# A change to a kernel

A Trainium2 kernel in Tile for eight cores. Each change is traced through the code before it is run; then its result is given, and at the end why.

## The inputs

From the reference program:

~~~python
kernel_name = 'mk_seq_postln_d1_jaxref_r4_4009cc'
~~~

The reference program's inputs, by name, type and shape, before any split over the cores:

~~~text
L0_attn_x: bfloat16 [2, 4096, 256]
L0_attn_sin: bfloat16 [1024, 16]
L0_attn_cos: bfloat16 [1024, 16]
L0_attn_decay: bfloat16 [16, 2, 1]
L0_attn_Wq: bfloat16 [256, 256]
L0_attn_Wv: bfloat16 [256, 256]
L0_attn_Wo: bfloat16 [256, 256]
L0_attn_Wg: bfloat16 [256, 256]
L0_attn_ln_g: bfloat16 [256]
L0_attn_ln_b: bfloat16 [256]
L0_ffn_gate_W: bfloat16 [256, 8]
L0_ffn_W1: bfloat16 [8, 256, 512]
L0_ffn_b1: bfloat16 [8, 512]
L0_ffn_W2: bfloat16 [8, 512, 256]
L0_ffn_b2: bfloat16 [8, 256]
~~~

## The kernel

This version passes the check below.

~~~python
import itertools
import numpy as np
import ml_dtypes
import concourse.bass as bass
import concourse.libnrt as libnrt
import concourse.replica_groups as rgroups
from concourse import mybir
F = mybir.dt.float32
B = mybir.dt.bfloat16
I32 = mybir.dt.int32
U32 = mybir.dt.uint32
ACT = mybir.ActivationFunctionType
ALU = mybir.AluOpType
AX = mybir.AxisListType
C = 56
CP = 64
CH = [2, 2, 2, 2]
EPS = 1e-5
_A = [("id", 128), ("hm", 32), ("bit", 7), ("one", 1), ("e8", 8)]
_B = [("dg", 128), ("off", 128), ("tri", 128), ("io", 64), ("id2", 128)]
def _offsets(spec):
    o, n = {}, 0
    for k, w in spec:
        o[k] = slice(n, n + w)
        n += w
    return o, n
def _tables():
    p = np.arange(128)
    v = {
        "id": np.eye(128),
        "hm": np.stack([(j * 8 + p // 16)[:, None] == np.arange(16)[None] for j in range(2)], 1).reshape(128, 32),
        "bit": np.stack([((127 - p) >> b) & 1 for b in range(7)], 1),
        "one": np.full((128, 1), 1.0 / 256),
        "e8": np.tile(np.arange(8), (128, 1)),
        "dg": np.eye(128) - 1.0 / 256,
        "off": np.full((128, 128), -1.0 / 256),
        "tri": p[:, None] < p[None, :],
        "io": np.tile(np.where(np.arange(64) < C, np.arange(64) + 1, 300), (128, 1)),
        "id2": 2 * np.eye(128),
    }
    return [np.concatenate([np.asarray(v[k], np.float32) for k, _ in s], 1).astype(ml_dtypes.bfloat16) for s in (_A, _B)]
def _carry_masks():
    m = np.zeros((8, 128, 3, 8), np.float32)
    for r in range(8):
        for k in range(3):
            s = r % 4 - 1 - k
            if s >= 0:
                m[r, :, k, (r // 4) * 4 + s] = 1.0
    return m.reshape(8, 128 * 24)
def _phys(arm, r):
    return libnrt.logical_to_physical_core_id(arm.logical - arm.logical % 8 + r, arm.node_id_4)
def _mask(arm, s, r):
    return rgroups.get_dma_mask_from_physical(_phys(arm, s), _phys(arm, r))
def input_shard_spec():
    return {"L0_attn_x": ("core_a", ("core_b", "hbm"), None)}
def kernel(tc, ins, outs):
    nc = tc.nc
    V, S, G, T = nc.vector, nc.scalar, nc.gpsimd, nc.tensor
    x = ins["L0_attn_x"]
    out = outs[0]
    pid = nc.gpsimd.partition_id()
    ta, tb = _tables()
    ca_d = nc.inline_tensor(ta)
    cb_d = nc.inline_tensor(tb)
    msk_d = nc.inline_tensor(_carry_masks())
    (oa, na), (ob_, nb_) = _offsets(_A), _offsets(_B)
    N8 = len(CH)
    with tc.sbuf_pool(name="sb", bufs=1) as sb, tc.sbuf_pool(name="wk", bufs=3) as wk, \
            tc.psum_pool(name="ps", bufs=2) as ps:
        eall = sb.tile([128, 8, 2], F, name="eall")
        every = sb.tile([128, 8, 8 * 256], B, name="every")
        xt = sb.tile([128, 8, 256], B, name="xt")
        csa = sb.tile([128, na], B, name="csa")
        csb = sb.tile([128, nb_], B, name="csb")
        K = {k: csa[:, s] for k, s in oa.items()}
        K.update({k: csb[:, s] for k, s in ob_.items()})
        dec = sb.tile([128, 32], B, name="dec")
        wr = {n: sb.tile([128, 2, 256], B, name="r" + n) for n in ("Wv", "Wq", "Wg", "Wo")}
        rows = sb.tile([36, 128], B, name="rows")
        gw = sb.tile([128, 2, 8], B, name="gw")
        b2r = sb.tile([64, 256], B, name="b2r")
        cmask = sb.tile([128, 3, 8], F, name="cmask")
        W1 = sb.tile([128, 8, 2, 512], B, name="W1")
        W2 = sb.tile([128, 8, 4, 256], B, name="W2")
        def wload(eng, n):
            eng.dma_start(wr[n][:], ins["L0_attn_" + n][:].rearrange("(k p) d -> p k d", p=128))
        nc.sync.dma_start(dec[:], ins["L0_attn_decay"][:].rearrange("h a b -> (h a b)").unsqueeze(0).to_broadcast([128, 32]))
        nc.scalar.dma_start(csa[:], ca_d[:])
        nc.sync.dma_start(xt[:, 0:4], x[0, 0:512, :].rearrange("(b p) d -> p b d", p=128))
        nc.scalar.dma_start(xt[:, 4:8], x[0, 512:1024, :].rearrange("(b p) d -> p b d", p=128))
        wload(nc.sync, "Wv")
        wload(nc.scalar, "Wq")
        wload(nc.sync, "Wg")
        nc.scalar.dma_start(csb[:], cb_d[:])
        wload(nc.sync, "Wo")
        nc.sync.dma_start(rows[0:32], ins["L0_ffn_b1"][:].rearrange("e (c p) -> (e c) p", p=128))
        nc.sync.dma_start(rows[32:34], ins["L0_attn_ln_g"][:].rearrange("(c p) -> c p", p=128))
        nc.sync.dma_start(rows[34:36], ins["L0_attn_ln_b"][:].rearrange("(c p) -> c p", p=128))
        nc.sync.dma_start(gw[:], ins["L0_ffn_gate_W"][:].rearrange("(k p) e -> p k e", p=128))
        ident = K["id"]
        E = mybir.EngineType
        sbt = lambda n, shp, dt=F: sb.tile(shp, dt, name=n)
        mh, warm, wz = sbt("mh", [128, 1]), sbt("warm", [128, 1]), sbt("wz", [128, 512], B)
        sq, fb, R, Q = sbt("sq", [128, 10, 16]), sbt("fb", [128, 7, 16]), sbt("R", [128, 4, 16]), sbt("Q", [128, 8, 16])
        Pb, zb = sbt("Pb", [128, 8, 16], B), sbt("zb", [128, 2, 16], B)
        lamc, lk, tmp16, eloc = sbt("lamc", [128, 2]), sbt("lk", [128, 2]), sbt("tmp16", [128, 2, 16]), sbt("eloc", [128, 2])
        tl, tk = sbt("tl", [128, 2, 16]), sbt("tk", [128, 2, 16])
        coef, cols, gb, nb1 = sbt("coef", [128, 2, 8]), sbt("cols", [128, 36]), sbt("gb", [128, 4]), sbt("nb1", [128, 32])
        WoG, WoB, Ig = (sbt(n, [128, 2, 264], B) for n in ("WoG", "WoB", "Ig"))
        ones, gsn, e8 = sbt("ones", [128, 128], B), sbt("gsn", [128, 8]), sbt("e8", [128, 8])
        xT = sbt("xT", [128, 2, 1024], B)
        wT = {n: sbt("t" + n, [128, 2, 256], B) for n in ("Wv", "Wq", "Wg")}
        most = sbt("most", [128, 1])
        mall = sbt("mall", [128, 8, 1])
        every2 = nc.dram_tensor("every2", [N8, 8, 128, 512], B)
        one1, cnt = sbt("one1", [128, 1], B), sbt("cnt", [1, 64])
        st = sbt("st", [128, 2, 1024])
        carry = sbt("carry", [128, 2])
        hTs = [sbt("hT%d" % i, [128, 4, 2, CP], B) for i in range(8)]
        hm = K["hm"].rearrange("p (j h) -> p j h", j=2)
        bits = K["bit"].unsqueeze(2).to_broadcast([128, 7, 16])
        lam0 = dec[:].rearrange("p (h a) -> p h a", a=2)[:, :, 1]
        def bank(tag, shp, dt=F):
            return ps.tile(shp, dt, name=tag, bufs=3 if tag == "fa" else 1 if tag == "po" else 2)
        def rsq(o, v, shp):
            V.tensor_scalar(o, v, EPS, None, ALU.add)
            G.tensor_tensor(o, o, mh[:].to_broadcast(shp), ALU.pow)
        def cp(eng, dst, src):
            if eng is S:
                S.copy(dst, src)
            else:
                eng.tensor_copy(dst, src)
        def transposes(dst, srcs, eng, tag):
            p = bank(tag, [128, 4, 128], B)
            for i, s_ in enumerate(srcs):
                T.transpose(p[:, i], s_, ident)
            cp(eng, dst, p[:, 0:len(srcs)])
        def wtrans(n, eng, tag):
            transposes(wT[n][:].rearrange("p k (c q) -> p k c q", q=128).rearrange("p k c q -> p (k c) q"),
                       [wr[n][:, c, k * 128:k * 128 + 128] for k in range(2) for c in range(2)], eng, tag)
        def transposes2(b0, eng, tag):
            p = bank(tag, [128, 2, 2, 128], B)
            for k in range(2):
                for b in range(2):
                    T.transpose(p[:, k, b], xt[:, b0 + b, k * 128:k * 128 + 128], ident)
            cp(eng, xT[:, :, b0 * 128:b0 * 128 + 256], p[:].rearrange("p k b q -> p k (b q)"))
        with tc.collective(replica_groups=[list(range(8))], shared_outs=[eall[:], every[:], mall[:], every2[:]], sems=8) as cc:
          with tc.manual_schedule(engines={E.PE, E.DVE, E.Activation, E.Pool, E.SP}):
            V.memset(wz[:], 0.0)
            G.memset(warm[:], 0.0)
            S.activation(warm[:], warm[:], ACT.Tanh)
            pw = bank("ph", [128, 512])
            for _ in range(8):
                T.matmul(pw[:], wz[:, 0:128], wz[:], start=True, stop=True)
            G.memset(b2r[:], 0.0)
            G.dma_start(cmask[:].rearrange("p a b -> p (a b)"), msk_d[bass.ds(pid, 1), :].rearrange("o (p c) -> (o p) c", p=128))
            for b in range(2):
                nc.sync.dma_start(b2r[b * 32:b * 32 + 8], ins["L0_ffn_b2"][:])
            G.memset(mh[:], -0.5)
            G.memset(ones[:], -1.0)
            G.memset(one1[:], 1.0)
            G.memset(most[:], 0.0)
            G.memset(Ig[:], 0.0)
            for h in hTs:
                G.memset(h[:, :, :, C:], 0.0)
            V.tensor_tensor(sq[:, 1], lam0, lam0, ALU.mult)
            V.tensor_copy(sq[:, 0], lam0)
            V.memset(Q[:, 7], 1.0)
            for b in range(1, 4):
                V.tensor_tensor(sq[:, b + 1], sq[:, b], sq[:, b], ALU.mult)
            V.scalar_tensor_tensor(fb[:, 0:4], sq[:, 0:4], 1.0, bits[:, 0:4], ALU.subtract, ALU.mult)
            V.tensor_tensor(sq[:, 5], sq[:, 4], sq[:, 4], ALU.mult)
            V.tensor_scalar(fb[:, 0:4], fb[:, 0:4], 1.0, None, ALU.add)
            V.tensor_tensor(sq[:, 6], sq[:, 5], sq[:, 5], ALU.mult)
            V.tensor_tensor(R[:, 0:2], fb[:, 0:2], fb[:, 2:4], ALU.mult)
            V.tensor_tensor(sq[:, 7], sq[:, 6], sq[:, 6], ALU.mult)
            V.scalar_tensor_tensor(fb[:, 4:7], sq[:, 4:7], 1.0, bits[:, 4:7], ALU.subtract, ALU.mult)
            V.tensor_tensor(sq[:, 8], sq[:, 7], sq[:, 7], ALU.mult)
            V.tensor_copy(Q[:, 6], sq[:, 7])
            V.tensor_scalar(fb[:, 4:7], fb[:, 4:7], 1.0, None, ALU.add)
            V.tensor_tensor(sq[:, 9], sq[:, 8], sq[:, 8], ALU.mult)
            V.tensor_tensor(Q[:, 4:6], Q[:, 6:8], sq[:, 8].unsqueeze(1).to_broadcast([128, 2, 16]), ALU.mult)
            V.tensor_tensor(R[:, 0:2], R[:, 0:2], fb[:, 4:6], ALU.mult)
            V.tensor_tensor(R[:, 2], R[:, 0], fb[:, 6], ALU.mult)
            V.tensor_tensor(Q[:, 0:4], Q[:, 4:8], sq[:, 9].unsqueeze(1).to_broadcast([128, 4, 16]), ALU.mult)
            V.tensor_tensor(R[:, 3], R[:, 1], R[:, 2], ALU.mult)
            V.tensor_tensor(tl[:], hm, sq[:, 0].unsqueeze(1).to_broadcast([128, 2, 16]), ALU.mult)
            V.tensor_tensor(Pb[:], Q[:], R[:, 3].unsqueeze(1).to_broadcast([128, 8, 16]), ALU.mult)
            transposes2(0, S, "py")
            wtrans("Wv", S, "ph")
            zp = bank("fa", [128, 2, 16])
            for k in range(2):
                for j in range(8):
                    T.matmul(zp[:, k], xt[:, j, k * 128:k * 128 + 128], Pb[:, j], start=j == 0, stop=j == 7)
            V.tensor_copy(zb[:], zp[:])
            wtrans("Wq", S, "py")
            ep = bank("fa", [128, 2, 16])
            for j in range(2):
                for k in range(2):
                    T.matmul(ep[:, j], wT["Wv"][:, k, j * 128:j * 128 + 128], zb[:, k], start=k == 0, stop=k == 1)
            V.tensor_tensor(tmp16[:], ep[:], hm, ALU.mult)
            V.tensor_reduce(eloc[:], tmp16[:], AX.X, ALU.add)
            inc = cc.remote_dma_broadcast_einops(eall[:], eloc[:], remote_sem=cc.sems[0], repeat="R p f -> S p R f")
            cc.wait_inc(cc.sems[0], inc, acquire=[eall[:]])
            wtrans("Wg", S, "ph")
            pc = bank("py", [128, 4, 128], B)
            T.transpose(pc[:, 0, 0:36], rows[:], ident[0:36, 0:36])
            po = bank("ph", [128, 4, 128], B)
            for k in range(2):
                for c in range(2):
                    T.transpose(po[:, k * 2 + c], wr["Wo"][:, c, k * 128:k * 128 + 128], ident)
            V.tensor_reduce(lamc[:], tl[:], AX.X, ALU.add)
            V.tensor_tensor(tk[:], hm, sq[:, 9].unsqueeze(1).to_broadcast([128, 2, 16]), ALU.mult)
            V.tensor_copy(cols[:], pc[:, 0, 0:36])
            V.tensor_reduce(lk[:], tk[:], AX.X, ALU.add)
            V.tensor_scalar(gb[:], cols[:, 32:36], 0.5, None, ALU.mult)
            V.tensor_tensor(lk[:], lk[:], lk[:], ALU.mult)
            for j in range(2):
                V.scalar_tensor_tensor(coef[:, j], cmask[:, 2], lk[:, j:j + 1], cmask[:, 1], ALU.mult, ALU.add)
            for j in range(2):
                V.scalar_tensor_tensor(coef[:, j], coef[:, j], lk[:, j:j + 1], cmask[:, 0], ALU.mult, ALU.add)
            pg = bank("py", [128, 2, 8])
            for k in range(2):
                for c in range(2):
                    T.matmul(pg[:, k], wr["Wo"][:, c, k * 128:k * 128 + 128], gw[:, c], start=c == 0, stop=c == 1)
            def fold(w, o):
                for k in range(2):
                    sc = gb[:, o + k:o + k + 1]
                    S.activation(w[:, k, 0:256], po[:, 2 * k:2 * k + 2].rearrange("p a b -> p (a b)"), ACT.Copy, scale=sc)
                    S.activation(w[:, k, 256:264], pg[:, k], ACT.Copy, scale=sc)
            for k in range(2):
                G.tensor_copy(Ig[:, k, k * 128:k * 128 + 128], ident)
                G.tensor_copy(Ig[:, k, 256:264], gw[:, k])
            G.tensor_scalar(nb1[:], cols[:, 0:32], -1.0, None, ALU.mult)
            G.tensor_copy(e8[:], K["e8"])
            for e, h in enumerate(hTs):
                G.tensor_copy(h[:, :, :, C], cols[:, e * 4:e * 4 + 4].unsqueeze(2).to_broadcast([128, 4, 2]))
            D = [dict() for _ in CH]
            first = [sum(CH[:i]) for i in range(N8)]
            def recv_carry():
                ct = sb.tile([128, 2, 8], F, name="ct")
                V.tensor_tensor(ct[:], eall[:].rearrange("p r j -> p j r"), coef[:], ALU.mult)
                V.tensor_reduce(carry[:], ct[:], AX.X, ALU.add)
                V.tensor_copy(W1[:, 0, 0, 0:2], eall[:, 0])
                for e in range(0, 8, 2):
                    for k in range(2):
                        nc.sync.dma_start(W1[:, e:e + 2, k], ins["L0_ffn_W1"][e:e + 2, k * 128:k * 128 + 128, :].rearrange("e p h -> p e h"))
                    nc.sync.dma_start(W2[:, e:e + 2], ins["L0_ffn_W2"][e:e + 2].rearrange("e (c p) d -> p e c d", p=128))
            def pre(ci):
                d = D[ci]
                NB, b0 = CH[ci], first[ci]
                n = NB * 128
                ts = slice(b0 * 128, b0 * 128 + n)
                tg = ("fa", "ph", "py", "fa")[ci]
                if ci:
                    transposes2(b0, S, tg)
                    yield
                pgt = bank(tg, [128, 2, n])
                for j in range(2):
                    for k in range(2):
                        T.matmul(pgt[:, j], wT["Wg"][:, k, j * 128:j * 128 + 128], xT[:, k, ts], start=k == 0, stop=k == 1)
                g2 = sb.tile([128, 2, n], B, name="g2_%d" % ci)
                th = wk.tile([128, 2, n], B, name="th", bufs=2)
                S.activation(th[:], pgt[:], ACT.Tanh, scale=0.5)
                d["g2"] = g2
                d["cx"] = cx = sb.tile([128, NB, 264], F, name="cx_%d" % ci)
                yield
                V.scalar_tensor_tensor(g2[:], th[:], 1.0, pgt[:], ALU.add, ALU.mult)
                yield
                for b in range(NB):
                    pb = bank(tg, [128, 264])
                    for j in range(2):
                        T.matmul(pb[:], xT[:, j, (b0 + b) * 128:(b0 + b) * 128 + 128], Ig[:, j], start=j == 0, stop=False)
                    for j in range(2):
                        T.matmul(pb[:], g2[:, j, b * 128:b * 128 + 128], WoB[:, j], start=False, stop=j == 1)
                    S.copy(cx[:, b], pb[:])
                    yield
            def front(ci):
                d = D[ci]
                NB, b0 = CH[ci], first[ci]
                n = NB * 128
                ts = slice(b0 * 128, b0 * 128 + n)
                g2, cx = d["g2"], d["cx"]
                def proj(w):
                    p = ps.tile([128, 2, n], F, name="fa", bufs=3)
                    for j in range(2):
                        for k in range(2):
                            T.matmul(p[:, j], wT[w][:, k, j * 128:j * 128 + 128], xT[:, k, ts], start=k == 0, stop=k == 1)
                    return p
                y = wk.tile([128, 2, n], B, name="y", bufs=2)
                z1 = wk.tile([128, 2, n], B, name="z1", bufs=2)
                sy = wk.tile([128, 2, n], B, name="sy", bufs=2)
                pv = proj("Wv")
                for j in range(2):
                    ini = carry[:, j:j + 1] if ci == 0 else st[:, j, b0 * 128 - 1:b0 * 128]
                    V.tensor_tensor_scan(st[:, j, ts], lamc[:, j:j + 1].to_broadcast([128, n]), pv[:, j], ini, ALU.mult, ALU.add)
                yield
                pq = proj("Wq")
                V.tensor_tensor(y[:], pq[:], st[:, :, ts], ALU.mult)
                yield
                pcn = ps.tile([128, 2, n], F, name="fa", bufs=3)
                for j in range(2):
                    for k in range(2):
                        T.matmul(pcn[:, j], K["dg"] if k == j else K["off"], y[:, k], start=k == 0, stop=k == 1)
                S.activation(sy[:], pcn[:], ACT.Square)
                V.tensor_tensor(z1[:], pcn[:], g2[:], ALU.mult)
                yield
                pst = ps.tile([128, NB], F, name="fa", bufs=3)
                for b in range(NB):
                    for j in range(2):
                        T.matmul(pst[:, b:b + 1], sy[:, j, b * 128:b * 128 + 128], K["one"], start=j == 0, stop=j == 1)
                ry = wk.tile([128, NB], F, name="ry")
                rsq(ry[:], pst[:], [128, NB])
                pas = []
                for b in range(NB):
                    pa = ps.tile([128, 264], F, name="fa", bufs=3)
                    for j in range(2):
                        T.matmul(pa[:], z1[:, j, b * 128:b * 128 + 128], WoG[:, j], start=j == 0, stop=j == 1)
                    pas.append(pa)
                yield
                r = wk.tile([128, NB, 264], F, name="r", bufs=2)
                mv = wk.tile([128, NB, 2], F, name="mv")
                lg = wk.tile([128, NB, 8], F, name="lg")
                bst = wk.tile([128, NB, V.BN_STATS_DIM], F, name="bst")
                for b in range(NB):
                    V.scalar_tensor_tensor(r[:, b], pas[b][:], ry[:, b:b + 1], cx[:, b], ALU.mult, ALU.add)
                for b in range(NB):
                    V.bn_stats(bst[:, b], r[:, b, 0:256])
                for b in range(NB):
                    V.bn_aggr(mv[:, b], bst[:, b])
                for b in range(NB):
                    V.scalar_tensor_tensor(lg[:, b], gsn[:], mv[:, b, 0:1], r[:, b, 256:264], ALU.mult, ALU.add)
                r1 = wk.tile([128, NB], F, name="r1")
                rsq(r1[:], mv[:, :, 1], [128, NB])
                m8 = wk.tile([128, NB, 8], F, name="m8")
                i8 = wk.tile([128, NB, 8], U32, name="i8")
                for b in range(NB):
                    V.max(m8[:, b], lg[:, b])
                for b in range(NB):
                    V.max_index(i8[:, b], m8[:, b], lg[:, b])
                ix = wk.tile([128, NB, 2], F, name="ix")
                V.tensor_copy(ix[:], i8[:, :, 0:2])
                M = wk.tile([128, NB, 2, 8], F, name="M")
                V.tensor_tensor(M[:], e8[:].unsqueeze(1).unsqueeze(1).to_broadcast([128, NB, 2, 8]),
                                ix[:].unsqueeze(3).to_broadcast([128, NB, 2, 8]), ALU.is_equal)
                mk = wk.tile([128, NB, 8], B, name="mk")
                V.tensor_tensor(mk[:], M[:, :, 0], M[:, :, 1], ALU.add)
                yield
                prk2 = ps.tile([128, 2, NB, 8], F, name="fa", bufs=3)
                prk = prk2[:, 0]
                T.matmul(prk.rearrange("p a b -> p (a b)"), K["tri"], mk[:].rearrange("p a b -> p (a b)"), start=True, stop=True)
                T.matmul(prk2[0:1, 1].rearrange("p a b -> p (a b)"), one1[:], mk[:].rearrange("p a b -> p (a b)"), start=True, stop=True)
                rkb = wk.tile([128, NB, 8], B, name="rkb")
                V.scalar_tensor_tensor(rkb[:], prk, 1.0, mk[:], ALU.add, ALU.mult)
                S.copy(cnt[:, b0 * 8:(b0 + NB) * 8], prk2[0:1, 1].rearrange("p a b -> p (a b)"))
                nm = wk.tile([128, NB], F, name="nm")
                V.scalar_tensor_tensor(nm[:], mv[:, :, 0], -1.0, r1[:], ALU.mult, ALU.mult)
                x1 = wk.tile([128, NB, 256], B, name="x1", bufs=4)
                for b in range(NB):
                    S.activation(x1[:, b], r[:, b, 0:256], ACT.Identity, bias=nm[:, b:b + 1], scale=r1[:, b:b + 1])
                io = K["io"].unsqueeze(1).to_broadcast([128, 8, CP])
                Sds = []
                for b in range(NB):
                    Sd = wk.tile([128, 8, CP], B, name="Sd")
                    V.tensor_tensor(Sd[:], io, rkb[:, b].unsqueeze(2).to_broadcast([128, 8, CP]), ALU.is_equal)
                    Sds.append(Sd)
                Sw = wk.tile([128, NB, 8, CP], B, name="Sw", bufs=4)
                XS = [wk.tile([128, 8, NB, C], B, name="XS%d" % k) for k in range(2)]
                ST = wk.tile([128, NB, 4, 128], B, name="ST", bufs=4)
                d.update(x1=x1, XS=XS, ST=ST)
                yield
                for b in range(NB):
                    Sd = Sds[b]
                    for k in range(2):
                        px = ps.tile([128, 8, C], F, name="fa", bufs=3)
                        T.matmul(px[:], x1[:, b, k * 128:k * 128 + 128], Sd[:, :, 0:C], start=True, stop=True)
                        cp(S if k else V, XS[k][:, :, b], px[:])
                    yield
                bc8 = lambda a: a.unsqueeze(2).to_broadcast([128, NB, 8])
                d8 = wk.tile([128, NB, 8], F, name="d8")
                V.tensor_tensor(d8[:], m8[:], m8[:, :, 0:1].to_broadcast([128, NB, 8]), ALU.subtract)
                V.tensor_tensor(d8[:], d8[:], bc8(r1[:]), ALU.mult)
                ex = wk.tile([128, NB, 8], F, name="ex")
                S.activation(ex[:], d8[:], ACT.Exp)
                Z = wk.tile([128, NB], F, name="Z")
                V.tensor_reduce(Z[:], ex[:], AX.X, ALU.add)
                den = wk.tile([128, NB], F, name="den")
                V.scalar_tensor_tensor(den[:], Z[:], 1e-8, ex[:, :, 0], ALU.mult, ALU.add)
                V.tensor_tensor(den[:], den[:], ex[:, :, 1], ALU.add)
                V.reciprocal(den[:], den[:])
                w12 = wk.tile([128, NB, 2], F, name="w12")
                V.tensor_tensor(w12[:], ex[:, :, 0:2], den[:].unsqueeze(2).to_broadcast([128, NB, 2]), ALU.mult)
                V.tensor_tensor(M[:], M[:], w12[:].unsqueeze(3).to_broadcast([128, NB, 2, 8]), ALU.mult)
                cw = wk.tile([128, NB, 8], F, name="cw")
                V.tensor_tensor(cw[:], M[:, :, 0], M[:, :, 1], ALU.add)
                for b in range(NB):
                    G.tensor_tensor(Sw[:, b], Sds[b][:], cw[:, b].unsqueeze(2).to_broadcast([128, 8, CP]), ALU.mult)
                G.tensor_copy(Sw[:, :, :, C], cw[:])
                cwb = wk.tile([128, NB, 32], B, name="cwb", bufs=4)
                G.memset(cwb[:], 0.0)
                G.tensor_copy(cwb[:, :, 0:8], cw[:])
                co = wk.tile([128, NB, 8], B, name="co", bufs=4)
                G.tensor_scalar(co[:], rkb[:], float(C), None, ALU.is_gt)
                G.tensor_tensor(co[:], co[:], cw[:], ALU.mult)
                d.update(Sw=Sw, cwb=cwb, co=co)
                yield
            def scatter(ci):
                d, NB = D[ci], CH[ci]
                ST, Sw, cwb = d["ST"], d["Sw"], d["cwb"]
                for b in range(NB):
                    transposes(ST[:, b], [Sw[:, b, 2 * q:2 * q + 2].rearrange("p a b -> p (a b)") for q in range(4)], S, "fa")
                    yield
                pct = ps.tile([32 * NB, 128], B, name="fa", bufs=3)
                T.transpose(pct[:], cwb[:].rearrange("p a b -> p (a b)"), ident)
                d["cwT"] = wk.tile([32 * NB, 128], B, name="cwT", bufs=4)
                S.copy(d["cwT"][:], pct[:])
                yield
            def first_layer(ci, e):
                d, NB = D[ci], CH[ci]
                if e == 0:
                    d["ye"] = wk.tile([128, 4, NB, 256], B, name="ye", bufs=4)
                w = NB * C
                ph = ps.tile([128, 4, w], F, name="ph")
                for c in range(4):
                    for k in range(2):
                        T.matmul(ph[:, c], W1[:, e, k, c * 128:c * 128 + 128], d["XS"][k][:, e].rearrange("p a b -> p (a b)"), start=k == 0, stop=k == 1)
                V.tensor_tensor(hTs[e][:, :, 0:NB, 0:C], ph[:].rearrange("p c (b s) -> p c b s", s=C),
                                nb1[:, e * 4:e * 4 + 4].unsqueeze(2).unsqueeze(3).to_broadcast([128, 4, NB, C]), ALU.max)
            def second_layer(ci, q, blocks, eng):
                d = D[ci]
                n = len(blocks)
                py = ps.tile([128, n, 256], F, name="py")
                for b in blocks:
                    for c in range(4):
                        for i in range(2):
                            T.matmul(py[i * 64:i * 64 + 64, b - blocks[0]], hTs[2 * q + i][:, c, b], W2[:, 2 * q + i, c], start=c == 0, stop=c == 3)
                cp(eng, d["ye"][:, q, blocks[0]:blocks[0] + n], py[:])
            def combine(ci, blocks, tag, dst=None):
                d = D[ci]
                n, g0 = len(blocks), first[ci] + blocks[0]
                last = n < CH[ci]
                if dst is not None:
                    ob = dst
                elif ci < 2:
                    ob = wk.tile([128, n, 256], B, name="ob")[:]
                    d["ob"] = ob
                else:
                    ob = every[:, 0, g0 * 256:(g0 + n) * 256].rearrange("p (b d) -> p b d", d=256)
                mv2 = wk.tile([128, n, 2], F, name="mv2")
                po2 = bank(tag, [128, n, 256])
                for k, b in enumerate(blocks):
                    T.matmul(po2[:, k], K["id2"], d["x1"][:, b], start=True, stop=False)
                    T.matmul(po2[:, k], d["cwT"][b * 32:b * 32 + 32], b2r[b * 32:b * 32 + 32], start=False, stop=False)
                    for q in range(4):
                        T.matmul(po2[:, k], d["ST"][:, b, q], d["ye"][:, q, b], start=False, stop=q == 3)
                    bst = wk.tile([128, V.BN_STATS_DIM], F, name="bst2")
                    V.bn_stats(bst[:], po2[:, k])
                    V.bn_aggr(mv2[:, k], bst[:])
                    yield
                r2 = wk.tile([128, n], F, name="r2")
                rsq(r2[:], mv2[:, :, 1], [128, n])
                yield
                if last:
                    V.tensor_scalar(ob[:, 0, :], po2[:, 0], mv2[:, 0, 0:1], r2[:, 0:1], ALU.subtract, ALU.mult)
                else:
                    nm2 = wk.tile([128, n], F, name="nm2")
                    V.scalar_tensor_tensor(nm2[:], mv2[:, :, 0], -1.0, r2[:], ALU.mult, ALU.mult)
                    for k in range(n):
                        S.activation(ob[:, k, :], po2[:, k], ACT.Identity, bias=nm2[:, k:k + 1], scale=r2[:, k:k + 1])
                yield
            def store(g0, n):
                for a_ in range(2):
                    dst = out[a_].rearrange("(r b p) d -> p r b d", r=4, p=128)
                    src = every[:, a_ * 4:a_ * 4 + 4].rearrange("p r (b d) -> p r b d", d=256)
                    for b in range(g0, g0 + n):
                        nc.sync.dma_start(dst[:, :, b], src[:, :, b])
            sems = iter(cc.sems[1:])
            def send(ci, blocks):
                d = D[ci]
                n, g0 = len(blocks), first[ci] + blocks[0]
                cs = slice(g0 * 256, (g0 + n) * 256)
                sem = next(sems)
                if ci < 2:
                    inc = cc.remote_dma_broadcast_einops(every[:, :, cs], d["ob"].rearrange("p a b -> p (a b)"), remote_sem=sem, repeat="R p f -> S p R f")
                    cc.wait_inc(sem, inc, acquire=[every[:, :, cs]])
                    store(g0, n)
                    return
                for arm in tc.SwitchCoreId([E.Pool, E.SP], n=128):
                    rk_ = arm.logical % 8
                    if rk_:
                        a = libnrt.CoreAddress.from_physical(_phys(arm, 0))
                        cc.remote_dma(every[:, rk_, cs], every[:, 0, cs], remote_sem=sem,
                                      pid=a.pnc, routing_id=a.rid, dma_engine_mask=_mask(arm, rk_, 0))
                    else:
                        cc.wait_entry_barrier(synchronizes=[])
                        tot = sum(bin(_mask(arm, s, 0)).count("1") for s in range(1, 8))
                        cc.wait_inc(sem, tot, acquire=[every[:, :, cs]])
                        store(g0, n)
            def tell():
                V.tensor_reduce(most[0:1], cnt[:], AX.X, ALU.max)
                sem = next(sems)
                inc = cc.remote_dma_broadcast_einops(mall[:], most[:], remote_sem=sem, repeat="R p f -> S p R f")
                cc.wait_inc(sem, inc, acquire=[mall[:]])
                full = sbt("full", [1, 1], I32)
                V.tensor_reduce(full[:], mall[0:1].rearrange("p r f -> p (r f)"), AX.X, ALU.max)
                return full
            def spill(cis):
                one = lambda nm, shp, dt=B: wk.tile(shp, dt, name=nm, bufs=1)
                xo, coT, row, ho, aT = (one(nm, [128, n_, 4, 128]) for nm, n_ in (("xo", 2), ("coT", 1), ("row", 1), ("ho", 4), ("aT", 2)))
                pair = [(D[ci], b) for ci in cis for b in range(CH[ci])]
                px = [bank("py", [128, 4, 128], B) for _ in range(2)]
                pc_ = bank("ph", [128, 4, 128], B)
                for n_, (d, b) in enumerate(pair):
                    for k in range(2):
                        T.transpose(px[k][:, n_], d["x1"][:, b, k * 128:k * 128 + 128], ident)
                    T.transpose(pc_[0:8, n_], d["co"][:, b], ident)
                for k in range(2):
                    V.tensor_copy(xo[:, k], px[k][:])
                V.tensor_copy(coT[0:8, 0], pc_[0:8])
                acc = [bank("fa", [128, 4, 128]) for _ in range(2)]
                for e in range(8):
                    pw_ = bank("fa", [128, 4, 128])
                    T.matmul(pw_[:], ident[0:8, e:e + 1].to_broadcast([8, 128]), coT[0:8, 0], start=True, stop=True)
                    V.tensor_copy(row[:, 0], pw_[:])
                    for c in range(4):
                        ph_ = bank("ph", [128, 4, 128])
                        for k in range(2):
                            T.matmul(ph_[:], W1[:, e, k, c * 128:c * 128 + 128], xo[:, k], start=k == 0, stop=k == 1)
                        V.scalar_tensor_tensor(ho[:, c], ph_[:], nb1[:, e * 4 + c:e * 4 + c + 1], row[:, 0], ALU.max, ALU.mult)
                    for c in range(4):
                        for k in range(2):
                            T.matmul(acc[k][:], W2[:, e, c, k * 128:k * 128 + 128], ho[:, c], start=e == 0 and c == 0, stop=e == 7 and c == 3)
                for k in range(2):
                    V.tensor_copy(aT[:, k], acc[k][:])
                for n_, (d, b) in enumerate(pair):
                    pb_ = bank("py", [128, 2, 128], B)
                    for k in range(2):
                        T.transpose(pb_[:, k], aT[:, k, n_], ident)
                    x1b = d["x1"][:, b]
                    V.scalar_tensor_tensor(x1b, pb_[:].rearrange("p a b -> p (a b)"), 0.5, x1b, ALU.mult, ALU.add)
            def step(g, n=1):
                for _ in range(n):
                    if next(g, g) is g:
                        return False
                return True
            def drain(g):
                while step(g):
                    pass
            pres = [pre(i) for i in range(N8)]
            fronts = [front(i) for i in range(N8)]
            step(pres[0])
            fold(WoB, 2)
            fold(WoG, 0)
            pe = bank("py", [128, 8])
            for k in range(2):
                T.matmul(pe[:], ones[:], gw[:, k], start=k == 0, stop=k == 1)
            V.tensor_copy(gsn[:], pe[:])
            recv_carry()
            step(fronts[0])
            step(fronts[0])
            step(pres[0])
            step(pres[1])
            step(pres[1])
            step(fronts[0])
            step(pres[0], 2)
            step(fronts[0])
            step(pres[1], 2)
            step(pres[2], 2)
            step(fronts[0])
            step(pres[1])
            step(fronts[0])
            step(fronts[0], 2)
            step(fronts[0])
          if True:
            drain(fronts[0])
            scat = [scatter(i) for i in range(N8)]
            both = [0, 1]
            todo = []
            lag = None
            fill = itertools.chain(pres[1], fronts[1], pres[2], scat[0], fronts[2], pres[3], scat[1], fronts[3], scat[2], scat[3])
            def work():
                if todo:
                    if isinstance(todo[0], tuple):
                        send(*todo.pop(0))
                    elif not step(todo[0]):
                        todo.pop(0)
                        work()
            for ci in range(N8):
                drain(pres[ci])
                drain(fronts[ci])
                for q in range(4):
                    for i in range(2):
                        first_layer(ci, 2 * q + i)
                        step(fill, 2)
                        if ci == N8 - 1:
                            work()
                    if lag:
                        second_layer(*lag, both if lag[0] < N8 - 1 else [0], S)
                        if lag[1] == 3:
                            drain(scat[lag[0]])
                            todo += [combine(lag[0], both, "po"), (lag[0], both)]
                    lag = (ci, q)
                    step(fill, 2)
                    work()
            for t in todo:
                send(*t) if isinstance(t, tuple) else drain(t)
            z = N8 - 1
            full = tell()
            second_layer(z, 3, [0], S)
            drain(scat[z])
            c0, c1 = combine(z, [0], "fa"), combine(z, [1], "fa")
            for q in range(4):
                second_layer(z, q, [1], V if q % 2 else S)
                step(c0)
            send(z, [0])
            drain(c1)
            send(z, [1])
            full = nc.values_load(full[:], min_val=0, max_val=128)
            with tc.If(full > C, preferred_fallthrough_block=True):
                spill([0, 1])
                spill([2, 3])
                sem, inc = next(sems), 0
                for ci in range(N8):
                    ob = wk.tile([128, 2, 256], B, name="ob")
                    drain(combine(ci, both, "po", ob[:]))
                    inc += cc.remote_dma_broadcast_einops(every2[ci], ob[:].rearrange("p a b -> p (a b)"), remote_sem=sem, repeat="R p f -> S R p f")
                cc.wait_inc(sem, inc, acquire=[every2[:]])
                for ci in range(N8):
                    for r_ in range(8):
                        t0 = (r_ % 4) * 1024 + ci * 256
                        nc.sync.dma_start(out[r_ // 4, t0:t0 + 256, :].rearrange("(b p) d -> p b d", p=128), every2[ci, r_].rearrange("p (b d) -> p b d", d=256))
~~~

## The check

Each version is built for the chip and then run in the instruction-level simulator with its race detector on. The run must end, and the outputs must be finite and agree with the reference within bounds. A version can fail by a data race, a semaphore race, a deadlock, NaN or inf, wrong values, a read of memory that it has not written, or a refusal by the build. The simulator fills memory that was never written with NaN and refuses most reads of bytes that still belong to an earlier tile. Tile gives a tile its slot at its first write; tiles of one tag take their slots in the order in which the code first writes them, while other ready work may be reordered; a deadlock over slots is found when the kernel is built.

## Change 1, to the kernel above

~~~diff
--- before.py
+++ after.py
@@ -121,7 +121,7 @@
         bits = K["bit"].unsqueeze(2).to_broadcast([128, 7, 16])
         lam0 = dec[:].rearrange("p (h a) -> p h a", a=2)[:, :, 1]
         def bank(tag, shp, dt=F):
-            return ps.tile(shp, dt, name=tag, bufs=3 if tag == "fa" else 1 if tag == "po" else 2)
+            return ps.tile(shp, dt, name=tag, bufs=1 if tag in ("po", "fb") else 2)
         def rsq(o, v, shp):
             V.tensor_scalar(o, v, EPS, None, ALU.add)
             G.tensor_tensor(o, o, mh[:].to_broadcast(shp), ALU.pow)
@@ -268,7 +268,7 @@
                 V.scalar_tensor_tensor(g2[:], th[:], 1.0, pgt[:], ALU.add, ALU.mult)
                 yield
                 for b in range(NB):
-                    pb = bank(tg, [128, 264])
+                    pb = bank("fa" if ci > 1 else tg, [128, 264])
                     for j in range(2):
                         T.matmul(pb[:], xT[:, j, (b0 + b) * 128:(b0 + b) * 128 + 128], Ig[:, j], start=j == 0, stop=False)
                     for j in range(2):
@@ -282,7 +282,7 @@
                 ts = slice(b0 * 128, b0 * 128 + n)
                 g2, cx = d["g2"], d["cx"]
                 def proj(w):
-                    p = ps.tile([128, 2, n], F, name="fa", bufs=3)
+                    p = ps.tile([128, 2, n], F, name="fa", bufs=2)
                     for j in range(2):
                         for k in range(2):
                             T.matmul(p[:, j], wT[w][:, k, j * 128:j * 128 + 128], xT[:, k, ts], start=k == 0, stop=k == 1)
@@ -298,14 +298,14 @@
                 pq = proj("Wq")
                 V.tensor_tensor(y[:], pq[:], st[:, :, ts], ALU.mult)
                 yield
-                pcn = ps.tile([128, 2, n], F, name="fa", bufs=3)
+                pcn = ps.tile([128, 2, n], F, name="fa", bufs=2)
                 for j in range(2):
                     for k in range(2):
                         T.matmul(pcn[:, j], K["dg"] if k == j else K["off"], y[:, k], start=k == 0, stop=k == 1)
                 S.activation(sy[:], pcn[:], ACT.Square)
                 V.tensor_tensor(z1[:], pcn[:], g2[:], ALU.mult)
                 yield
-                pst = ps.tile([128, NB], F, name="fa", bufs=3)
+                pst = ps.tile([128, NB], F, name="fa", bufs=2)
                 for b in range(NB):
                     for j in range(2):
                         T.matmul(pst[:, b:b + 1], sy[:, j, b * 128:b * 128 + 128], K["one"], start=j == 0, stop=j == 1)
@@ -313,12 +313,12 @@
                 rsq(ry[:], pst[:], [128, NB])
                 pas = []
                 for b in range(NB):
-                    pa = ps.tile([128, 264], F, name="fa", bufs=3)
+                    pa = ps.tile([128, 264], F, name="fa", bufs=2)
                     for j in range(2):
                         T.matmul(pa[:], z1[:, j, b * 128:b * 128 + 128], WoG[:, j], start=j == 0, stop=j == 1)
                     pas.append(pa)
                 yield
-                r = wk.tile([128, NB, 264], F, name="r", bufs=2)
+                r = wk.tile([128, NB, 264], F, name="r", bufs=3)
                 mv = wk.tile([128, NB, 2], F, name="mv")
                 lg = wk.tile([128, NB, 8], F, name="lg")
                 bst = wk.tile([128, NB, V.BN_STATS_DIM], F, name="bst")
@@ -332,6 +332,7 @@
                     V.scalar_tensor_tensor(lg[:, b], gsn[:], mv[:, b, 0:1], r[:, b, 256:264], ALU.mult, ALU.add)
                 r1 = wk.tile([128, NB], F, name="r1")
                 rsq(r1[:], mv[:, :, 1], [128, NB])
+                yield
                 m8 = wk.tile([128, NB, 8], F, name="m8")
                 i8 = wk.tile([128, NB, 8], U32, name="i8")
                 for b in range(NB):
@@ -346,7 +347,7 @@
                 mk = wk.tile([128, NB, 8], B, name="mk")
                 V.tensor_tensor(mk[:], M[:, :, 0], M[:, :, 1], ALU.add)
                 yield
-                prk2 = ps.tile([128, 2, NB, 8], F, name="fa", bufs=3)
+                prk2 = bank("fb", [128, 2, NB, 8])
                 prk = prk2[:, 0]
                 T.matmul(prk.rearrange("p a b -> p (a b)"), K["tri"], mk[:].rearrange("p a b -> p (a b)"), start=True, stop=True)
                 T.matmul(prk2[0:1, 1].rearrange("p a b -> p (a b)"), one1[:], mk[:].rearrange("p a b -> p (a b)"), start=True, stop=True)
@@ -372,7 +373,7 @@
                 for b in range(NB):
                     Sd = Sds[b]
                     for k in range(2):
-                        px = ps.tile([128, 8, C], F, name="fa", bufs=3)
+                        px = bank("fb" if ci else ("ph", "py", "fa", "fb")[2 * b + k], [128, 8, C])
                         T.matmul(px[:], x1[:, b, k * 128:k * 128 + 128], Sd[:, :, 0:C], start=True, stop=True)
                         cp(S if k else V, XS[k][:, :, b], px[:])
                     yield
@@ -408,9 +409,9 @@
                 d, NB = D[ci], CH[ci]
                 ST, Sw, cwb = d["ST"], d["Sw"], d["cwb"]
                 for b in range(NB):
-                    transposes(ST[:, b], [Sw[:, b, 2 * q:2 * q + 2].rearrange("p a b -> p (a b)") for q in range(4)], S, "fa")
+                    transposes(ST[:, b], [Sw[:, b, 2 * q:2 * q + 2].rearrange("p a b -> p (a b)") for q in range(4)], S, "fb")
                     yield
-                pct = ps.tile([32 * NB, 128], B, name="fa", bufs=3)
+                pct = bank("fb", [32 * NB, 128], B)
                 T.transpose(pct[:], cwb[:].rearrange("p a b -> p (a b)"), ident)
                 d["cwT"] = wk.tile([32 * NB, 128], B, name="cwT", bufs=4)
                 S.copy(d["cwT"][:], pct[:])
@@ -519,7 +520,7 @@
                 V.tensor_copy(coT[0:8, 0], pc_[0:8])
                 acc = [bank("fa", [128, 4, 128]) for _ in range(2)]
                 for e in range(8):
-                    pw_ = bank("fa", [128, 4, 128])
+                    pw_ = bank("fb", [128, 4, 128])
                     T.matmul(pw_[:], ident[0:8, e:e + 1].to_broadcast([8, 128]), coT[0:8, 0], start=True, stop=True)
                     V.tensor_copy(row[:, 0], pw_[:])
                     for c in range(4):
@@ -567,6 +568,7 @@
             step(pres[1], 2)
             step(pres[2], 2)
             step(fronts[0])
+            step(fronts[0])
             step(pres[1])
             step(fronts[0])
             step(fronts[0], 2)
@@ -577,7 +579,18 @@
             both = [0, 1]
             todo = []
             lag = None
-            fill = itertools.chain(pres[1], fronts[1], pres[2], scat[0], fronts[2], pres[3], scat[1], fronts[3], scat[2], scat[3])
+            def mix(*gs):
+                gs = list(gs)
+                while gs:
+                    for g in list(gs):
+                        if not step(g):
+                            gs.remove(g)
+                        else:
+                            yield
+            def early(i):
+                return itertools.islice(fronts[i], 5)
+            fill = itertools.chain(pres[1], early(1), mix(itertools.chain(fronts[1], scat[0]), itertools.chain(pres[2], early(2), pres[3])),
+                                   mix(itertools.chain(fronts[2], scat[1]), early(3)), fronts[3], scat[2], scat[3])
             def work():
                 if todo:
                     if isinstance(todo[0], tuple):
~~~

### Trace

1. Hunks in diff order.
 - `bank`: tag "fa" drops from 3 to 2 bufs, new tag "fb" has 1, "po" 1, others 2.
 - `pre`: `pb` uses "fa" when `ci > 1`.
 - `proj`, `pcn`, `pst`, `pa`: "fa" with `bufs=2`.
 - `r`: 2 to 3 bufs. A new `yield` follows `rsq(r1...)`.
 - `prk2`: "fb". `px`: "fb", except that front 0 takes ph, py, fa, fb.
 - `scatter`: both uses move to "fb". `spill`: `pw_` moves to "fb".
 - One more `step(fronts[0])` in the manual part.
 - `fill`: `mix` and `early` interleave the generators.

2. PSUM count. Before: fa 3 + ph 2 + py 2 + po 1 = 8. After: fa 2 + fb 1 + ph 2 + py 2 + po 1 = 8. The Trainium skill gives 8 banks of 2 KiB per partition. The largest "fb" tile is `pw_`, [128,4,128] fp32 = 2048 B; `px` is 8·56·4 = 1792 B. All eight former `bufs=3` sites are converted, so no tag has mixed counts. The space fits exactly.

3. SBUF. `r` grows by 2·264·4 = 2112 B per partition. A rough sum gives about 121,000 B in `sb` (every 32768, W1 and W2 32768, st 8192, hTs 8192, cx 8448 and the rest) and about 84,000 B in `wk` (ye 16384, XS 10752, Sw 8192, ST 8192, spill tiles 10240, r 6336 and the rest). That is near 205,000 B against the roughly 208 KiB = 212,992 B that the Trainium skill calls usable. More than 7 KB is left.

4. Generator counts for front 0. The yields are now pv, pq, pcn, pas, r, mk, prk, px b0, px b1, end: 10. The manual steps are 1+1+1+1+1+1 (added)+1+2+1 = 10. The step after `step(pres[1])` is still the prk step, so nothing has shifted out of the manual region.

5. Does "fa" with two slots deadlock in the manual part, where engines follow code order? Sequence: `pgt0`, `pv`, `pq`, `pcn`, `pb0`, `pb1`, `pst`, `pa0`, `pa1`, later `px` of b=1, k=0.
 - `pgt0` holds one slot until `V.scalar_tensor_tensor(g2...)`. `pv` takes the other, and `pq` must wait for both scans on V. The scans need `carry` and `pv`, nothing after `pq`.
 - `y` reads `pq`, then V's g2 releases `pgt0`, so `pcn` proceeds. S squares `pcn` and V writes `z1`.
 - `pb0` and `pb1` are freed by `S.copy(cx...)`, which is behind the square. `pst` is freed by V's `tensor_scalar`, so `pa0` and `pa1` get both slots.

6. Both slots are now held by `pas` until the r step. What lies between? `step(pres[1], 2)`: g2, then `pb` with ci=1, tag "ph". `step(pres[2], 2)`: `transposes2` and `pgt` in "py". No "fa" write falls there, so V reaches `pas[b]` without depending on a third "fa" tile. The cycle does not form.

7. Front 0's `px` tags. At b=0,k=0 "ph" follows `pb` of pres[1], freed by S. At b=0,k=1 "py" needs a second slot because `pgt2` still holds one; the other belonged to the transposes2 tile, freed by S's copy, which stands earlier on S. At b=1,k=0 "fa" is free after r. At b=1,k=1 "fb" follows `prk2`, whose readers `rkb` (V) and `cnt` (S) are both earlier on their queues. All four are free in time.

8. Does `fill` respect data order? `early(1)` is after `pres[1]`, so `d["g2"]` exists. In mix A, `early(2)` stands behind `pres[2]` in one chain. In mix B, `early(3)` runs after `pres[3]` of mix A. The scan state `st[:, j, b0 * 128 - 1]` for ci=2 is written by `early(1)`, and for ci=3 by `early(2)`, both before. `scat[1]` follows `fronts[1]`, which mix A finishes. `islice` asks for five items and then stops without a sixth, so the later `fronts[i]` resumes at mk. If `drain` exhausts a generator first, `islice` and `chain` pass over it.

9. Trips. Each ci makes 4·6 = 24 fill steps. In ci=0: early(1) 5, then 19 of mix A's 21 (fronts[1]+scat[0] 8; pres[2]+early(2)+pres[3] 3+5+5). In ci=1: the 2 left, mix B 5+3+5 = 13, fronts[3] 5, scat[2] 3, one of scat[3]. In ci=2 the rest ends.

10. Slots under the mix. The five steps of `early` end with the stt that reads `pas`, so both "fa" slots are given back inside it. While `early(2)` holds `pas`, the partner chain is fronts[1]'s tail or scat[0], all "fb". While pres[3] holds `pgt` in "fa", the partner has already ended, and its own `pb` comes after g2. In mix B, the tail of fronts[2] and scat[1] use "fb" only, beside early(3) on "fa". `pgt2` in "py" is freed by step 7 of ci=0, before `second_layer(0, 0)` in q=1.

11. Does single-slot "fb" form a cycle? Each tile is written by T and emptied by V or S before the next is needed. `XS` has 3 slots; XS of front 3 waits for `first_layer(0, 7)`, coded in ci=0 and using "ph" only. `scat` copies go into `ST` and `cwT`, 4 slots each. No emptying waits for a later "fb" tile.

12. SBUF tags with two fronts in flight. `r`, `mv`, `r1`, `lg`, `m8` have 3 slots; two fronts at most are alive, in ascending order. `y`, `z1`, `sy` have 2 and die by the r step. `Sd` has 3 for two per front, but the next front's prk step comes after the previous front's end. Each reuse has an earlier release.

13. Tail. `c0` and `c1` hold two "fa" banks at most; `scat[z]` now uses "fb". In `spill`, `acc` takes both "fa" banks through all eight e, and `pw_` is "fb", emptied into `row` each trip. The second spill's `acc` waits for the `aT` copies, which precede it.

14. Semaphores: the order of `next(sems)` through `todo`, `tell` and `send` is untouched, and no wait was removed. Operands keep legal engines: V and S read PSUM, G does not.

15. Weighing. No fault was found. The riskiest access is a new "fa" tile while `pas` fills both slots; by steps 6 and 10 no "fa" write falls there. What remains is a slot deadlock through scheduling outside the manual part, or SBUF space. The forecast is a pass.

Verdict before the run: it passes the check (chance of passing: 84 in 100).

### Result

The version passed the check.

## Why change 1 passed

A near version deadlocked:

~~~text
concourse.bass_interp.DeadlockException: Deadlock detected!
Tile fa_2384 (needed by I-2385, InstMatmult from kernel.py::524) is waiting for a slot of tag 'fa' (without tag= or offset=, a tile's tag is its name) of pool 'ps' (bufs=2); all of that tag's slots are held by fa_2355, fa_2356.
Tile ph_2395 (needed by I-2396, InstMatmult from kernel.py::529) is waiting for a slot of tag 'ph' (without tag= or offset=, a tile's tag is its name) of pool 'ps' (bufs=2); all of that tag's slots are held by ph_2387, ph_2391.
If the tiles on a line above must be live at the same time, raise bufs= for their tag or give some of them another tag.
[cut]
~~~

From that version to this one:

~~~diff
--- before.py
+++ after.py
@@ -521,5 +521,5 @@
                 acc = [bank("fa", [128, 4, 128]) for _ in range(2)]
                 for e in range(8):
-                    pw_ = bank("fa", [128, 4, 128])
+                    pw_ = bank("fb", [128, 4, 128])
                     T.matmul(pw_[:], ident[0:8, e:e + 1].to_broadcast([8, 128]), coT[0:8, 0], start=True, stop=True)
                     V.tensor_copy(row[:, 0], pw_[:])
~~~

The place most exposed by dropping "fa" from 3 slots to 2 is `spill`. `acc = [bank("fa", [128, 4, 128]) for _ in range(2)]` accumulates from `start=e == 0 and c == 0` to `stop=e == 7 and c == 3`, so both tiles stay live until the `aT` copies after the loop. Each trip also needs `pw_` for the mask row. In the passing kernel the third "fa" slot held it; here `pw_ = bank("fb", [128, 4, 128])` does, and `V.tensor_copy(row[:, 0], pw_[:])` empties that slot.

The near version differs only in leaving `pw_` on "fa". Its message has `fa_2384` waiting while `fa_2355` and `fa_2356` hold both slots. A tile takes its slot at its first write, so at e=0 `pw_` goes ahead of `acc`; counting ids from 2355 puts 2384 at `pw_` of e=1. From there `row` is not refilled, `V.scalar_tensor_tensor(ho[:, c], ...)` cannot read it, and `ph_2387` and `ph_2391` are not freed for `ph_2395`. `acc` cannot finish without that trip.

The deciding rule, from the code and the message: tiles live together must not outnumber their tag's slots. That deadlock is found while building, so nothing reaches a chip.

The trace in hindsight. The forecast was right. Step 13 decided it: `acc` takes both "fa" banks through all eight e, while `pw_` sits in "fb" and is emptied each trip. The near version's message confirms that pairing. Step 15 names another place, the "fa" tile beside `pas`, as the riskiest; that also holds, as steps 6 and 10 count. Recounted: ten yields against ten manual steps, 24 fill steps per ci, 21 items in mix A, 13 in mix B, and PSUM 2+1+2+2+1 = 8. Step 3 rested on rough sums of SBUF, and step 15 left slot scheduling outside the manual part open; the build and the run settle both for this version.

To carry over. When a change lowers the slot count of a PSUM tag, list every region using that tag, rare branches such as `spill` included, and count tiles held across a loop plus those each trip needs. Start from the second trip, since a tile takes its slot only at its first write.
